# A change to a kernel

A Trainium2 kernel in raw Bass. Each change is traced through the code before it is run; then its result is given, and at the end why.

## The inputs

From the reference program:

~~~python
kernel_name = 'mk_xattn_ffn_d1_seqx_r8_43a415'
~~~

The reference program's inputs, by name, type and shape:

~~~text
x: float32 [128, 64, 128]
ctx_1024: float32 [128, 64, 128]
L0_xattn_Wq: float32 [128, 128]
L0_xattn_bq: float32 [128]
L0_xattn_Wk: float32 [128, 128]
L0_xattn_bk: float32 [128]
L0_xattn_Wv: float32 [128, 128]
L0_xattn_bv: float32 [128]
L0_xattn_Wo: float32 [128, 128]
L0_xattn_bo: float32 [128]
L0_ffn_Wr: float32 [8, 128]
L0_ffn_br: float32 [8]
L0_ffn_W1: float32 [8, 512, 128]
L0_ffn_b1: float32 [8, 512]
L0_ffn_W2: float32 [8, 128, 512]
L0_ffn_b2: float32 [8, 128]
~~~

## The kernel

This version passes the check below. Parts that the changes do not touch are left out, as marked.

~~~python
import concourse.bass as bass
from concourse import mybir
from contextlib import ExitStack
import numpy as np
P = 128
D = 128
SEQ = 64
BATCH = 128
TOK = BATCH * SEQ
NT = TOK // P
GT = 4
NG = NT // GT
GW = GT * P
H = 16
DK = D // H
HP = H // 2
E = 8
# ... lines 18 to 20 left out
NB = TOK // P + E - 1
PADS = NB - TOK // P
ROWS = E * CAP + PADS * P
ST = 8
NS = NT // ST
RR = 8
ID, MU, RS = D, D + 1, D + 2
RW = D + 4
# ... lines 29 to 36 stand in the diff
    c = np.zeros((P, C_END), np.float32)
    p = np.arange(P)
# ... lines 39 to 48 stand in the diff
    c[:, C_BLK:C_BLK + NB] = np.arange(NB)
    c[:, C_EPS] = EPS
    c[:, C_1H:C_1H + ST] = 1.5
    pad = np.zeros((P, RW), np.float32)
# ... lines 53 to 73 stand in the diff
        self.it, self.r, self.ring = it, r, ring
        self.n = it * ring + r
    def back(self, k):
        q, r = divmod(self.r - k, self.ring)
        return Step(self.it + q if q else self.it, r, self.ring)
    def turn(self, k):
        return self.it * (self.ring // k) + self.r // k + 1
    def batch(self, m):
        if self.r != m % ST:
# ... lines 83 to 90 stand in the diff
def steps(eng, first, last, ring, body, peel=0, tail=0):
    lo = -(-max(first, peel) // ring)
    hi = (last - tail) // ring
    for n in range(first, lo * ring):
        body(Step(n // ring, n % ring, ring))
    if hi - lo > 1:
        with eng.Fori(lo, hi) as it:
            for r in range(ring):
                body(Step(it, r, ring))
    else:
# ... lines 101 to 106 stand in the diff
    x_v = x.rearrange("(t p) d -> p t d", p=P)
    rows = nc.dram_tensor("rows", (ROWS, RW), f32).ap()
    ctx = ExitStack()
    with ctx:
        def sb(name, *shape, dt=f32):
            return ctx.enter_context(nc.sbuf_tensor(name, list(shape), dt))
        def sem(name):
            return ctx.enter_context(nc.semaphore(name))
        def sems(name, n):
            return [sem(f"{name}{i}") for i in range(n)]
        X = sb("X", P, NT, RW)
        BIG = sb("BIG", P, 3 * TOK)
        QT = BIG[:, 0:TOK]
        KT = BIG[:, TOK:2 * TOK]
        V = BIG[:, 2 * TOK:3 * TOK]
        C = sb("C", P, C_END)
        ident = C[:, C_ID:C_ID + P]
        W = sb("W", P, W_END)
        WQ, WK, WV, WO, BV = (W[:, a:a + D] for a in (W_Q, W_K, W_V, W_O, W_BV))
# ... lines 126 to 148 stand in the diff
        PT = sb("PT", P, 2, HP, P)
        XN = SB[:].rearrange("p r (t d) -> p (r t) d", d=D)[:, 0:2 * GT, :].rearrange("p (r t) d -> p r t d", r=2)
# ... lines 151 to 157 stand in the diff
            v = BIG[:, at:at + n]
            if len(shape) == 2:
                v = v.rearrange("p (a b) -> p a b", a=shape[0])
            if len(shape) == 3:
                v = v.rearrange("p (a b c) -> p a b c", a=shape[0], b=shape[1])
            return v, at + n
        at = 0
        PADR, at = big(at, RW)
        CMP, at = big(at, NB * E)
        TE, at = big(at, 6, E)
        TB, at = big(at, 4, NB)
        TABI, at = big(at, 2, NB)
        TABI = TABI[0:1].bitcast(i32)
        WE, at = big(at, E, WEW)
        RT, at = big(at, RR, RW)
        RN, at = big(at, 4, P)
        XT, at = big(at, 2, P)
        km = KM[:].rearrange("p r h k -> p (r h k)")
        W2 = km[:, 0:E * F].rearrange("p (e c d) -> p e c d", e=E, c=FC)
        WS = km[:, E * F:E * F + 4 * WEW].rearrange("p (r f) -> p r f", r=4)
        HT = SB[:, 0, :].rearrange("p (r f) -> p r f", r=2)
# ... lines 179 to 183 left out
        PS = ctx.enter_context(nc.psum_tensor("PS", [P, 8 * 512], f32))
        def bank(k, n=1):
            return PS[:, 512 * k:512 * (k + n)]
        con_in, w_in, ids_in, w2_in = sem("con_in"), sem("w_in"), sem("ids_in"), sem("w2_in")
        x_in, ct_in = sems("x_in", 4), sems("ct_in", 4)
        stat_done, mv_done, sd_done, rstd_done, xn_done = (sem(n) for n in ("stat_done", "mv_done", "sd_done", "rstd_done", "xn_done"))
        xt_done, xnt_ready = sem("xt_done"), sem("xnt_ready")
        q_done, k_done, v_done = sem("q_done"), sem("k_done"), sem("v_done")
# ... lines 192 to 205 stand in the diff
            sem(n) for n in ("lgp_done", "lg_ready", "top_done", "eq_done", "pref_done", "best_done", "hot_done"))
# ... lines 207 to 221 stand in the diff
            def load_group(s):
                def go(before):
                    if before:
                        sp.wait_ge(stat_done, s.n - 3)
                    sp.dma_start(X[:, bass.ds(s.n * GT, GT), 0:D], x_v[:, bass.ds(s.n * GT, GT), :]).then_inc(x_in[s.r], 16)
                    if isinstance(s.n, int) and s.n == 0:
                        sp.dma_start(C[:], con).then_inc(con_in, 16)
                        sp.dma_start(W[:], wts).then_inc(w_in, 16)
                        sp.dma_start(IDS[:], ids).then_inc(ids_in, 16)
                    if before:
                        sp.wait_ge(v_done, s.n - 3)
                        sp.wait_ge(k_done, s.n - 3)
                    sp.dma_start(CT[:, s.r, :], ctxT[:, bass.ds(s.n * GW, GW)]).then_inc(ct_in[s.r], 16)
                go(not isinstance(s.n, int) or s.n >= 4)
            steps(sp, 0, NG, 4, load_group, peel=4)
            sp.wait_ge(zeroed, 2)
            def spread(s):
                sp.wait_ge(q_kept, s.n + 1)
                sp.sem_inc(spread_go, 1)
# ... lines 241 to 247 stand in the diff
                        sp.dma_start(KM[own, s.r, j, :], KT[own, at]).then_inc(km_in[s.r], 16)
            steps(sp, 0, NG, 2, spread, peel=2)
            sp.wait_ge(s_done, NT)
# ... lines 251 to 257 stand in the diff
            sp.wait_ge(padr_in, 16)
            for k in range(PADS):
                sp.dma_start(rows[E * CAP + k * P:E * CAP + (k + 1) * P, :], PADR[:]).then_inc(pads_out, 16)
            sp.wait_ge(cnt_ready, 1)
            for e in range(E):
                end = sp.value_load(CNTI[0:1, e:e + 1], min_val=0, max_val=ROWS - P)
                sp.dma_start(rows[bass.ds(end, P), :], PADR[:]).then_inc(pads_out, 16)
            sp.wait_ge(tab_ready, 1)
            sp.wait_ge(pads_out, 16 * (PADS + E))
            def load_block(s):
                whole = not isinstance(s.n, int)
# ... lines 269 to 277 left out
        def _(pool):
# ... lines 279 to 293 left out
            def newton(j, first, last):
                for k in range(first, last):
                    turn, part = divmod(k, 4)
# ... lines 297 to 300 left out
                    elif part == 2:
                        op = nc.gpsimd.tensor_tensor(YY[:], C[:, C_1H:C_1H + ST], YY[:], ALU.subtract)
                    else:
                        end = Y[:] if turn < INV_STEPS // 4 - 1 else X[:, bass.ds(j * ST, ST), RS]
                        op = nc.gpsimd.tensor_tensor(end, YY[:], Y[:], ALU.mult)
# ... lines 306 to 319 stand in the diff
                if j is not None:
                    pool.wait_ge(dest_done, j + 1)
                    for q in range(4):
                        need(pool, routed[q], 16 * (ST // 4) * j)
                    pool.sem_inc(sent, 1)
                    nc.gpsimd.tensor_copy(DESTI[:], DEST[:]).then_inc(desti_done, 1)
                    pool.wait_ge(desti_done, j + 1)
                    pool.sem_inc(sent, 1)
# ... lines 328 to 331 left out
                j = s.batch(M_INV[1])
                if j is not None:
                    newton(j, 6, INV_STEPS)
# ... lines 335 to 347 stand in the diff
                nc.gpsimd.indirect_dma_start(
                    out=out, out_offset=bass.IndirectOffsetOnAxis(ap=RT[:, s.r, ID:ID + 1].bitcast(i32), axis=0),
                    in_=YO[:, s.r, :], in_offset=None, bounds_check=last_token, oob_is_err=False).then_inc(y_out[s.r], 16)
            steps(pool, 0, NB, RR, home)
            for r in range(RR):
                pool.wait_ge(y_out[r], 16 * len(range(r, NB, RR)))
        @block.scalar
        def _(act):
            act.wait_ge(con_in, 16)
            def root(n, dst, src, slots, mv, sd, rstd):
                need(act, rstd, n + 1 - slots)
                act.wait_ge(mv, n + 1)
                nc.scalar.activation(dst, src, ACT.Sqrt, bias=C[:, C_EPS:C_EPS + 1]).then_inc(sd, 1)
            def keep(t):
                whole = not isinstance(t.n, int)
# ... lines 363 to 369 left out
                nc.scalar.copy(XNT[:, s.r, :], bank(s.r)).then_inc(xnt_ready, 1)
# ... lines 371 to 373 left out
                nc.scalar.activation(KT[:, bass.ds(s.n * GW, GW)], bank(4 + s.r), ACT.Identity, bias=BQK[:, 1:2]).then_inc(k_kept, 1)
                act.wait_ge(v_done, s.n + 1)
                nc.scalar.copy(V[:, bass.ds(s.n * GW, GW)], bank(6 + s.r)).then_inc(v_kept, 1)
                act.wait_ge(q_done, s.n + 1)
# ... lines 378 to 417 stand in the diff
                whole = not isinstance(s.n, int)
                if whole or 1 <= s.n < NB + 1:
                    b = s.back(1)
                    act.wait_ge(bx_done, b.n + 1)
                    need(act, h_done, b.n - 1)
                    nc.scalar.copy(XT[:, b.r % 2, :], bank(b.r % 2)[:, 0:P]).then_inc(bxt_ready, 1)
                if whole or s.n < NB:
# ... lines 425 to 427 left out
                    nc.scalar.copy(WS[:, s.r % 4, :], WE[:, bass.ds(ex, 1), :].rearrange("p e f -> p (e f)")).then_inc(ws_ready, 1)
                if whole or s.n >= 2:
                    b = s.back(2)
                    act.wait_ge(hb_done, b.n + 1)
                    nc.scalar.activation(HT[:, b.r % 2, :], HT[:, b.r % 2, :], ACT.Relu).then_inc(h_ready, 1)
# ... lines 433 to 439 stand in the diff
                nc.vector.tensor_tensor(ms[:, 1, :], v0, v1, ALU.add)
                nc.vector.tensor_tensor(ms[:, 2, :], m0, m1, ALU.subtract).then_inc(half, 1)
# ... lines 442 to 449 stand in the diff
            def inverse(n, inv, root, sd, rstd, done):
                need(dve, done, n)
                dve.wait_ge(sd, n + 1)
                nc.vector.reciprocal(inv, root).then_inc(rstd, 1)
# ... lines 454 to 456 left out
            def stage1(s):
                whole = not isinstance(s.n, int)
                if whole or s.n < NG:
                    dve.wait_ge(x_in[s.r], 16 * (s.it + 1))
                    xg = X[:, bass.ds(s.n * GT, GT), 0:D]
                    need(dve, half_done, s.n)
                    for t in range(GT):
                        last = nc.vector.bn_stats(STAT[:, t, :], xg[:, t, :])
# ... lines 465 to 471 stand in the diff
                    xb = X[:, bass.ds(b.n * GT, GT), 0:D]
                    inverse(b.n, RSTD[:], SD[:, b.r % 2, :], sd_done, rstd_done, xn_done)
                    for t in range(GT):
                        last = normalise(XN[:, b.r % 2, t, :], xb[:, t, :], MV[:, b.r % 2, 0, t:t + 1], RSTD[:, t:t + 1])
                    last.then_inc(xn_done, 1)
                if not whole and s.n == 1:
# ... lines 478 to 483 stand in the diff
            nc.vector.tensor_copy(BASE[:], C[:, C_BASE:C_BASE + E]).then_inc(base_carry, 1)
            def stage3_early(s):
                j = s.batch(M_TOP)
                if j is not None:
                    need(dve, dest_done, j)
# ... lines 489 to 495 stand in the diff
                    dve.wait_ge(lg_ready, j + 1)
                    nc.vector.tensor_reduce(TOP[:], LG[:], axis=AX.X, op=ALU.max).then_inc(top_done, 1)
                    dve.wait_ge(top_done, j + 1)
                    nc.vector.tensor_tensor(PREF[:], LG[:], TOP[:].unsqueeze(2).to_broadcast([P, ST, E]), ALU.is_ge).then_inc(eq_done, 1)
                j = s.batch(M_HOT)
                if j is not None:
                    dve.wait_ge(eq_done, j + 1)
                    nc.vector.tensor_tensor(LG[:], PREF[:], C[:, C_PREF:C_PREF + E].unsqueeze(1).to_broadcast([P, ST, E]), ALU.mult).then_inc(pref_done, 1)
                    dve.wait_ge(pref_done, j + 1)
                    nc.vector.tensor_reduce(TOP[:], LG[:], axis=AX.X, op=ALU.max).then_inc(best_done, 1)
# ... lines 506 to 510 left out
                if j is not None:
                    dve.wait_ge(rank_done, j + 1)
# ... lines 513 to 515 left out
                    nc.vector.tensor_tensor(POS[:], bank(7)[:, RK:RK + (ST + 1) * E].rearrange("p (t e) -> p t e", e=E),
                                            BASE[:].unsqueeze(1).to_broadcast([P, ST + 1, E]), ALU.add).then_inc(pos_done, 1)
                    dve.wait_ge(pos_done, j + 1)
                    nc.vector.tensor_copy(BASE[:], POS[:, ST, :]).then_inc(base_carry, 1)
                    nc.vector.tensor_tensor(LG[:], POS[:, 0:ST, :], HOT[:, 0:ST, :], ALU.mult).then_inc(posm_done, 1)
                    dve.wait_ge(posm_done, j + 1)
# ... lines 522 to 554 stand in the diff
                    j = s.batch(M_BN + t)
                    if j is not None:
                        if isinstance(s.n, int):
                            dve.wait_ge(x1_done, j * ST + t + 1)
                        x1 = X[:, bass.ds(j * ST + t, 1), 0:D].rearrange("p a d -> p (a d)")
                        nc.vector.bn_stats(STAT2[:, t, :], x1).then_inc(stat2, 1)
# ... lines 561 to 568 stand in the diff
                    nc.vector.tensor_scalar(VAR2[:], VAR2[:], EPS, None, ALU.add).then_inc(seed_step, 1)
                    dve.wait_ge(seed_step, 4 * j + 1)
                    nc.vector.tensor_scalar(YY[:].bitcast(i32), VAR2[:].bitcast(i32), 1, None, ALU.logical_shift_right).then_inc(seed_step, 1)
                    dve.wait_ge(seed_step, 4 * j + 2)
                    nc.vector.tensor_scalar(Y[:].bitcast(i32), YY[:].bitcast(i32), -1.0, float(0x5f3759df), ALU.mult, ALU.add).then_inc(seed_step, 1)
                    dve.wait_ge(seed_step, 4 * j + 3)
# ... lines 575 to 583 stand in the diff
            nc.vector.tensor_copy(CNTI[:], BASE[0:1, :]).then_inc(cnt_ready, 1)
            made = [0]
            def link(ins):
# ... lines 587 to 613 left out
            def ffn(s):
                whole = not isinstance(s.n, int)
# ... lines 616 to 620 left out
                if whole or 2 <= s.n < NB + 2:
# ... lines 622 to 624 left out
                    nc.vector.tensor_tensor(HT[:, b.r % 2, :].rearrange("p (c t) -> p c t", c=FC),
                                            bank(2 + b.r % 2).rearrange("p (c t) -> p c t", c=FC),
                                            WS[:, b.r % 4, F:F + FC].unsqueeze(2).to_broadcast([P, FC, P]),
                                            ALU.add).then_inc(hb_done, 1)
                if whole or s.n >= 3:
# ... lines 630 to 632 left out
                    nc.vector.tensor_tensor(YO[:, b.r, :], bank(4 + b.r % 2)[:, 0:D],
                                            WS[:, b.r % 4, F + FC:WEW], ALU.add).then_inc(yx_done, 1)
                    dve.wait_ge(yx_done, b.n + 1)
                    nc.vector.tensor_tensor(YO[:, b.r, :], YO[:, b.r, :], RT[:, b.r, 0:D], ALU.add).then_inc(yo_ready, 1)
            steps(dve, 0, NB + 3, RR, ffn, peel=RR, tail=3)
        @block.tensor
        def _(pe):
# ... lines 640 to 645 stand in the diff
                nc.tensor.matmul(bank(4 + s.r % 2), WK, CT[:, s.r, :], start=True, stop=True).then_inc(k_done, 1)
                pe.wait_ge(xn_done, s.n + 1)
                need(pe, xnt_ready, s.n - 1)
                for t in range(GT):
                    last = nc.tensor.transpose(bank(s.r % 2)[:, t * P:(t + 1) * P], XN[:, s.r % 2, t, :], ident)
                last.then_inc(xt_done, 1)
# ... lines 652 to 657 stand in the diff
                        last = nc.tensor.matmul(bank(6 + s.r % 2)[h, b * SEQ:(b + 1) * SEQ], CT[:, s.r, b * SEQ:(b + 1) * SEQ],
                                                WV[:, h], start=True, stop=True)
                last.then_inc(v_done, 1)
                pe.wait_ge(xnt_ready, s.n + 1)
                need(pe, q_kept, s.n - 1)
                nc.tensor.matmul(bank(2 + s.r % 2), WQ, XNT[:, s.r % 2, :], start=True, stop=True).then_inc(q_done, 1)
# ... lines 664 to 742 stand in the diff
                    sums = bank(7)[:, RK:RK + (ST + 1) * E]
                    nc.tensor.matmul(sums, COUNT[:, 0, :], HOT[:].rearrange("p t e -> p (t e)"), start=True, stop=False)
                    for t in range(ST):
# ... lines 746 to 755 stand in the diff
                pe.wait_ge(rn_done, s.n + 1)
                need(pe, bxt_ready, s.n - 1)
                nc.tensor.transpose(bank(s.r % 2)[:, 0:P], RN[:, s.r % 4, :], ident).then_inc(bx_done, 1)
            def ffn(s):
                whole = not isinstance(s.n, int)
# ... lines 761 to 764 left out
                if whole or 1 <= s.n < NB + 1:
# ... lines 766 to 769 left out
                    for c in range(FC):
                        last = nc.tensor.matmul(bank(2 + b.r % 2)[:, c * P:(c + 1) * P], WS[:, b.r % 4, c * P:(c + 1) * P],
# ... lines 772 to 777 left out
                if whole or s.n >= 2:
# ... lines 779 to 781 left out
                    for c in range(FC):
                        w = W2[:, bass.ds(ex, 1), c, :].rearrange("p a d -> p (a d)")
                        last = nc.tensor.matmul(bank(4 + b.r % 2)[:, 0:D], HT[:, b.r % 2, c * P:(c + 1) * P], w,
# ... lines 785 to 816 left out
~~~

## The check

Each version is built for the chip and then run in the instruction-level simulator with its race detector on. The run must end, and the outputs must be finite and agree with the reference within bounds. A version can fail by a data race, a semaphore race, a deadlock, NaN or inf, wrong values, a read of memory that it has not written, or a refusal by the build. The simulator fills memory that was never written with NaN and refuses most reads of bytes that still belong to an earlier tile.

## Change 1, to the kernel above

~~~diff
--- before.py
+++ after.py
@@ -29,8 +29,8 @@
 WEW = F + FC + D
 EPS = 1e-5
 SCALE = float(1.0 / np.sqrt(np.float32(DK)))
-C_ID, C_TRI, C_ONE, C_OB, C_PREF, C_BASE, C_LIM, C_BLK, C_EPS, C_1H, C_END = np.cumsum(
-    [0, P, P, P, 2 * 32, E, E, NT, NB, 1, ST]).tolist()
+C_ID, C_TRI, C_ONE, C_OWN, C_DEN, C_SEL, C_PREF, C_BASE, C_LIM, C_BLK, C_EPS, C_1H, C_END = np.cumsum(
+    [0, P, P, P, 2 * DK, GT * 64, GT * P, E, E, NT, NB, 1, ST]).tolist()
 (W_Q, W_K, W_V, W_BQ, W_BK, W_O, W_BV, W_BO, W_R, W_BR, W_END) = np.cumsum(
     [0, D, D, D, 1, 1, D, P, D, E, E]).tolist()
 def constants():
@@ -39,10 +39,14 @@
     c[:, C_ID:C_ID + P] = np.eye(P)
     c[:, C_TRI:C_TRI + P] = p[:, None] < p[None, :]
     c[:, C_ONE:C_ONE + P] = 1
-    for s in range(2):
-        for r in range(2):
-            a = C_OB + 32 * s + 16 * s + DK * r
-            c[SEQ * r:SEQ * r + SEQ, a:a + DK] = 1
+    for r in range(2):
+        half = slice(SEQ * r, SEQ * r + SEQ)
+        c[half, C_OWN + DK * r:C_OWN + DK * (r + 1)] = 1
+        for t in range(GT):
+            for z in range(2):
+                c[half, C_DEN + 64 * t + 32 * z + 16 * z + DK * r + t:C_DEN + 64 * t + 32 * z + 16 * z + DK * (r + 1):GT] = 1
+    for t in range(GT):
+        c[:, C_SEL + P * t:C_SEL + P * (t + 1)] = (p[:, None] // DK == p[None, :] // DK) & (p[:, None] % DK == t)
     c[:, C_PREF:C_PREF + E] = E - np.arange(E)
     c[:, C_BASE:C_BASE + E] = CAP * np.arange(E)
     c[:, C_LIM:C_LIM + NT] = P * np.arange(NT)
@@ -53,21 +57,22 @@
     pad[:, ID] = np.full(P, TOK, np.int32).view(np.float32)
     ids = np.ascontiguousarray(np.arange(TOK, dtype=np.int32).reshape(NT, P).T)
     return c, pad, ids
-M_BN = 4
-M_MOM = 11
-M_INV = (15, 16)
-M_SEED = 12
-M_CEN = 14
-M_TR = 16
-M_LG = 17
-M_TOP = 22
-M_HOT = 23
-M_RANK = 23
-M_POS = 24
+L_RD = 6
+L_MUL = 7
+L_X1 = 8
+M_BN = L_X1 + 1
+M_MOM = M_BN + ST - 1
+M_SEED = 17
+M_INV = (18, 19)
+M_TR = L_X1 + 2
+M_LG = M_TR + 1
+M_TOP = 20
+M_HOT = 21
+M_RANK = 21
+M_POS = 22
+M_OUT = 22
 INV_STEPS = 12
-M_XR = 24
-M_OUT = M_XR + 3
-RK = 2 * P + ST * E
+RK = 2 * P + 2 * ST * E
 STEPS = NT - ST + M_OUT + ST // 2
 class Step:
     def __init__(self, it, r, ring):
@@ -83,8 +88,6 @@
             return None
         j = self.it - m // ST if m >= ST else self.it
         return None if isinstance(j, int) and not 0 <= j < NS else j
-    def last_batch(self, m):
-        return isinstance(self.it, int) and self.batch(m) == NS - 1
 def need(eng, sem, value):
     if not isinstance(value, int) or value > 0:
         eng.wait_ge(sem, value)
@@ -101,6 +104,9 @@
         hi = lo
     for n in range(hi * ring, last):
         body(Step(n // ring, n % ring, ring))
+def each_step(body):
+    for n in range(STEPS):
+        body(Step(n // ST, n % ST, ST))
 def build(nc, x, ctxT, wts, we, w2, con, pad, ids, out):
     f32, i32 = mybir.dt.float32, mybir.dt.int32
     ALU, ACT, AX = mybir.AluOpType, mybir.ActivationFunctionType, mybir.AxisListType
@@ -126,23 +132,20 @@
         BO = W[:, W_BO:W_BO + D]
         BQK = W[:, W_BQ:W_BQ + 2]
         WR, BR = W[:, W_R:W_R + E], W[:, W_BR:W_BR + E]
-        XC = sb("XC", P, ST, D)
         X1T = sb("X1T", P, 4, 2, P)
         STAT2, MS2 = sb("STAT2", P, ST, 6), sb("MS2", P, 4, ST)
-        MINUS, VAR2 = sb("MINUS", P, ST), sb("VAR2", P, ST)
+        VAR2 = sb("VAR2", P, ST)
         HALF, Y, YY = sb("HALF", P, ST), sb("Y", P, ST), sb("YY", P, ST)
         LG, PREF = sb("LG", P, ST, E), sb("PREF", P, ST, E)
         TOP = sb("TOP", P, ST)
         HOT = sb("HOT", P, ST + 1, E, dt=mybir.dt.bfloat16)
         COUNT = sb("COUNT", P, 2, P, dt=mybir.dt.bfloat16)
-        XR = sb("XR", P, 4, RW)
         BASE = sb("BASE", P, E)
         POS = sb("POS", P, ST + 1, E)
         DEST = sb("DEST", P, ST)
         STAT, MS = sb("STAT", P, GT, 6), sb("MS", P, 4, GT)
         MV = sb("MV", P, 2, 2, GT)
         SD, RSTD = sb("SD", P, 2, GT), sb("RSTD", P, GT)
-        QS = sb("QS", P, 2, GW)
         KM = sb("KM", P, 2, HP, GW)
         SB = sb("SB", P, 2, H * SEQ)
         MX = sb("MX", P, 2, H)
@@ -151,7 +154,8 @@
         XNT = SB[:, 1, :].rearrange("p (r w) -> p r w", r=2)
         CT = PT[:].rearrange("p r (k a) d -> p (r k) (a d)", k=2)
         VP = sb("VP", P, 2, 2, HP, 32)
-        RD = sb("RD", P, P)
+        NUM = sb("NUM", P, 8, P)
+        RD = sb("RD", P, 2, P)
         OT = sb("OT", P, 2, P)
         def big(at, *shape):
             n = int(np.prod(shape))
@@ -192,14 +196,15 @@
         q_kept, k_kept, v_kept = sem("q_kept"), sem("k_kept"), sem("v_kept")
         bo_mm, bo_ready, xb_done = sem("bo_mm"), sem("bo_ready"), sem("xb_done")
         zeroed = sem("zeroed")
-        qs_in, km_in = sems("qs_in", 2), sems("km_in", 2)
+        km_in = sems("km_in", 2)
         vp_done = sem("vp_done")
         s_done, mx_done, sub_done, exp_done = (sem(n) for n in ("s_done", "mx_done", "sub_done", "exp_done"))
         pt_done, pt_ready, od_done, rd_done, ot_ready = (sem(n) for n in ("pt_done", "pt_ready", "od_done", "rd_done", "ot_ready"))
         wo_done, x1_done = sem("wo_done"), sem("x1_done")
-        scores_go, spread_go = sem("scores_go"), sem("spread_go")
+        spread_go = sem("spread_go")
         half_done, gap_done, half2, gap2 = (sem(n) for n in ("half_done", "gap_done", "half2", "gap2"))
-        stat2, mv2, inv_step, xc_done, scaled = (sem(n) for n in ("stat2", "mv2", "inv_step", "xc_done", "scaled"))
+        stat2, mv2, inv_step, scaled = (sem(n) for n in ("stat2", "mv2", "inv_step", "scaled"))
+        num_kept, rdx_done, wr_mm, wr_ready = (sem(n) for n in ("num_kept", "rdx_done", "wr_mm", "wr_ready"))
         seed_step = sem("seed_step")
         id_done, xt2_done, x1t_ready = (sem(n) for n in ("id_done", "xt2_done", "x1t_ready"))
         lgp_done, lg_ready, top_done, eq_done, pref_done, best_done, hot_done = (
@@ -207,15 +212,13 @@
         rank_done, zero_row, pos_done, posm_done, dest_done, desti_done = (
             sem(n) for n in ("rank_done", "zero_row", "pos_done", "posm_done", "dest_done", "desti_done"))
         base_carry = sem("base_carry")
-        routed, sent, xr_ready = sems("routed", 4), sem("sent"), sem("xr_ready")
+        routed, sent = sems("routed", 4), sem("sent")
         padr_in, pads_out = sem("padr_in"), sem("pads_out")
         cnt_ready, tab_step, tab_ready = sem("cnt_ready"), sem("tab_step"), sem("tab_ready")
         rt_in, ws_ready, y_out = sems("rt_in", RR), sem("ws_ready"), sems("y_out", RR)
         we_in, rn_done = sem("we_in"), sem("rn_done")
         bx_done, bxt_ready, h_done, hb_done, h_ready = (sem(n) for n in ("bx_done", "bxt_ready", "h_done", "hb_done", "h_ready"))
         y_done, yx_done, yo_ready = sem("y_done"), sem("yx_done"), sem("yo_ready")
-        def tr_bank(j, i):
-            return i if isinstance(j, int) and j == NS - 1 else 7
         block = ctx.enter_context(nc.Block())
         @block.sync
         def _(sp):
@@ -241,7 +244,6 @@
                 need(sp, s_done, GT * (s.n - 1))
                 sp.sem_inc(spread_go, 1)
                 at = bass.ds(s.n * GW, GW)
-                sp.dma_start(QS[:, s.r, :], QT[:, at]).then_inc(qs_in[s.r], 16)
                 for g in range(2):
                     for j in range(HP):
                         own = slice(SEQ * g + DK * j, SEQ * g + DK * (j + 1))
@@ -251,7 +253,6 @@
             sp.dma_start(W2, w2).then_inc(w2_in, 16)
             sp.wait_ge(vp_done, NT)
             for r in range(2):
-                sp.wait_ge(qs_in[r], 16 * (NG // 2))
                 sp.wait_ge(km_in[r], 16 * H * (NG // 2))
             sp.dma_start(PADR[:], pad).then_inc(padr_in, 16)
             sp.dma_start(WE[:], we).then_inc(we_in, 16)
@@ -306,14 +307,13 @@
                     op.then_inc(inv_step, 1)
                     pool.wait_ge(inv_step, INV_STEPS * j + k + 1)
             def masks(s):
-                whole = not isinstance(s.n, int)
-                if whole or 3 <= s.n < NT + 3:
-                    t = s.back(3)
+                if s.n < NT:
+                    t = s
                     need(pool, od_done, t.n - 1)
                     for z in range(2):
                         dst = VP[:, t.r % 2].rearrange("p b (c z) m -> p (b c) z m", z=2)[:, :, z, 16 * z:16 * z + 16].rearrange("p g (r w) -> p g r w", w=DK)
                         v = V[:, bass.ds(t.n * P, P)].rearrange("p (g z w) -> p g z w", z=2, w=DK)[:, :, z, :].unsqueeze(2).to_broadcast([P, 8, 2, DK])
-                        own = C[:, C_OB:C_OB + 16].rearrange("p (r w) -> p r w", w=DK).unsqueeze(1).to_broadcast([P, 8, 2, DK])
+                        own = C[:, C_OWN:C_OWN + 2 * DK].rearrange("p (r w) -> p r w", w=DK).unsqueeze(1).to_broadcast([P, 8, 2, DK])
                         last = nc.gpsimd.tensor_tensor(dst, v, own, ALU.mult)
                     last.then_inc(vp_done, 1)
                 j = s.batch(M_OUT)
@@ -335,13 +335,12 @@
                 for t in range(ST):
                     j = s.batch(M_OUT + t // 2)
                     if j is not None:
-                        pool.wait_ge(xr_ready, j * ST + t + 1)
                         pool.sem_inc(sent, 1)
                         nc.gpsimd.indirect_dma_start(
                             out=rows, out_offset=bass.IndirectOffsetOnAxis(ap=DESTI[:, t:t + 1], axis=0),
-                            in_=XR[:, t % 4, :], in_offset=None,
+                            in_=X[:, j * ST + t, :], in_offset=None,
                             bounds_check=last_row, oob_is_err=False).then_inc(routed[t % 4], 16)
-            steps(pool, 0, STEPS, ST, masks, peel=32, tail=STEPS - NT)
+            each_step(masks)
             def home(s):
                 pool.wait_ge(yo_ready, s.n + 1)
                 pool.sem_inc(sent, 1)
@@ -378,40 +377,27 @@
                 nc.scalar.activation(QT[:, bass.ds(s.n * GW, GW)], bank(2 + s.r), ACT.Identity, bias=BQK[:, 0:1]).then_inc(q_kept, 1)
             steps(act, 0, NG + 1, 2, keep, peel=4, tail=1)
             def softmax(s):
-                whole = not isinstance(s.n, int)
+                n = s.n
+                if 3 <= n < NT + 3:
+                    act.wait_ge(od_done, n - 2)
+                    need(act, ot_ready, n - 10)
+                    nc.scalar.copy(NUM[:, (n - 3) % 8, :], bank(6)[:, P * ((n - 3) % 2):P * ((n - 3) % 2) + P]).then_inc(num_kept, 1)
+                if 1 <= n < NT + 1:
+                    act.wait_ge(pt_done, 2 * (n - 1) + 1)
+                    nc.scalar.copy(PT[:, (n - 1) % 2, 0:4, :].rearrange("p a b -> p (a b)"), bank(4)).then_inc(pt_ready, 1)
                 for i in range(4):
-                    j = s.batch(M_CEN + i)
-                    if j is not None:
-                        act.wait_ge(mv2, j + 1)
-                        need(act, xt2_done, 4 * j - 3 + i)
-                        for t in (2 * i, 2 * i + 1):
-                            last = nc.scalar.activation(XC[:, t, :], X[:, bass.ds(j * ST + t, 1), 0:D].rearrange("p a d -> p (a d)"),
-                                                        ACT.Identity, bias=MINUS[:, t:t + 1])
-                        last.then_inc(xc_done, 1)
-                for i in range(4):
-                    all_now, alone = s.last_batch(M_TR + 1), s.last_batch(M_TR + 1 + i)
-                    j = NS - 1 if all_now else None if alone else s.batch(M_TR + 1 + i)
+                    j = s.batch(M_TR + 2 * i)
                     if j is not None:
                         act.wait_ge(xt2_done, 4 * j + i + 1)
                         need(act, lgp_done, 4 * j - 3 + i)
-                        nc.scalar.copy(X1T[:, i].rearrange("p t d -> p (t d)"), bank(tr_bank(j, i))[:, 0:2 * P]).then_inc(x1t_ready, 1)
-                for t in range(ST):
-                    j = s.batch(M_XR + t // 2)
-                    if j is not None:
-                        turn = 2 * j + t // 4
-                        need(act, routed[t % 4], 16 * turn)
-                        act.wait_ge(inv_step, INV_STEPS * (j + 1))
-                        nc.scalar.copy(XR[:, t % 4, :], X[:, bass.ds(j * ST + t, 1), :].rearrange("p a w -> p (a w)")).then_inc(xr_ready, 1)
-                if whole or 1 <= s.n < NT + 1:
-                    b = s.back(1)
-                    need(act, od_done, b.n - 1)
-                    for half in range(2):
-                        act.wait_ge(pt_done, 2 * b.n + half + 1)
-                        nc.scalar.copy(PT[:, b.r % 2, 4 * half:4 * half + 4, :].rearrange("p a b -> p (a b)"), bank(4 + half)).then_inc(pt_ready, 1)
-                if whole or s.n < NT:
-                    act.wait_ge(sub_done, s.n + 1)
-                    nc.scalar.activation(SB[:, s.r % 2, :], SB[:, s.r % 2, :], ACT.Exp, scale=SCALE).then_inc(exp_done, 1)
-            steps(act, 0, STEPS, ST, softmax, peel=32, tail=STEPS - NT)
+                        nc.scalar.copy(X1T[:, i].rearrange("p t d -> p (t d)"), bank(6)[:, 2 * P:4 * P]).then_inc(x1t_ready, 1)
+                if 1 <= n < NT + 1:
+                    act.wait_ge(pt_done, 2 * (n - 1) + 2)
+                    nc.scalar.copy(PT[:, (n - 1) % 2, 4:8, :].rearrange("p a b -> p (a b)"), bank(4)).then_inc(pt_ready, 1)
+                if n < NT:
+                    act.wait_ge(sub_done, n + 1)
+                    nc.scalar.activation(SB[:, n % 2, :], SB[:, n % 2, :], ACT.Exp, scale=SCALE).then_inc(exp_done, 1)
+            each_step(softmax)
             act.wait_ge(we_in, 16)
             act.wait_ge(tab_ready, 1)
             def ffn(s):
@@ -433,7 +419,7 @@
             steps(act, 0, NB + 2, RR, ffn, peel=RR, tail=2)
         @block.vector
         def _(dve):
-            def moments(n, st, ms, mean, minus, var, half, gap, mv, var_read):
+            def moments(n, st, ms, mean, var, half, gap, mv, var_read):
                 m0, m1, v0, v1 = (st[:, :, k] for k in (1, 4, 2, 5))
                 need(dve, mv, n)
                 nc.vector.tensor_tensor(ms[:, 0, :], m0, m1, ALU.add)
@@ -442,8 +428,6 @@
                 dve.wait_ge(half, n + 1)
                 need(dve, *var_read)
                 nc.vector.tensor_scalar(mean, ms[:, 0, :], 0.5, None, ALU.mult)
-                if minus is not None:
-                    nc.vector.tensor_scalar(minus, ms[:, 0, :], -0.5, None, ALU.mult)
                 nc.vector.scalar_tensor_tensor(ms[:, 3, :], ms[:, 2, :], 0.25, ms[:, 2, :], ALU.mult, ALU.mult).then_inc(gap, 1)
                 dve.wait_ge(gap, n + 1)
                 nc.vector.scalar_tensor_tensor(var, ms[:, 1, :], 1.0 / D, ms[:, 3, :], ALU.mult, ALU.add).then_inc(mv, 1)
@@ -465,7 +449,7 @@
                     last.then_inc(stat_done, 1)
                     dve.wait_ge(stat_done, s.n + 1)
                     need(dve, xn_done, s.n - 1)
-                    moments(s.n, STAT, MS, MV[:, s.r % 2, 0, :], None, MV[:, s.r % 2, 1, :], half_done, gap_done, mv_done, (sd_done, s.n - 1))
+                    moments(s.n, STAT, MS, MV[:, s.r % 2, 0, :], MV[:, s.r % 2, 1, :], half_done, gap_done, mv_done, (sd_done, s.n - 1))
                 if whole or 1 <= s.n < NG + 1:
                     b = s.back(1)
                     need(dve, xt_done, b.n - 1)
@@ -478,6 +462,8 @@
                     dve.wait_ge(w_in, 16)
                     dve.wait_ge(bo_mm, 1)
                     nc.vector.tensor_tensor(BO, bank(7)[:, 0:D], BO, ALU.add).then_inc(bo_ready, 1)
+                    dve.wait_ge(wr_mm, 1)
+                    nc.vector.scalar_tensor_tensor(WR, bank(7)[:, D:D + E], -1.0 / D, WR, ALU.mult, ALU.add).then_inc(wr_ready, 1)
             steps(dve, 0, NG + 1, 4, stage1, peel=4, tail=1)
             nc.vector.memset(HOT[:, ST, :], 0.0).then_inc(zero_row, 1)
             nc.vector.tensor_copy(COUNT[:].rearrange("p a b -> p (a b)"), C[:, C_TRI:C_TRI + 2 * P]).then_inc(zero_row, 1)
@@ -489,7 +475,7 @@
                     need(dve, hot_done, j)
                     dve.wait_ge(lgp_done, 4 * j + 4)
                     dve.wait_ge(inv_step, INV_STEPS * (j + 1))
-                    nc.vector.tensor_tensor(PREF[:], bank(7)[:, 2 * P:2 * P + ST * E].rearrange("p (t e) -> p t e", e=E),
+                    nc.vector.tensor_tensor(PREF[:], bank(7)[:, 2 * P + ST * E * (j % 2):2 * P + ST * E * (j % 2 + 1)].rearrange("p (t e) -> p t e", e=E),
                                             X[:, bass.ds(j * ST, ST), RS:RS + 1].to_broadcast([P, ST, E]), ALU.mult).then_inc(scaled, 1)
                     dve.wait_ge(scaled, j + 1)
                     nc.vector.tensor_tensor(LG[:], PREF[:], BR.unsqueeze(1).to_broadcast([P, ST, E]), ALU.add).then_inc(lg_ready, 1)
@@ -522,33 +508,37 @@
                     need(dve, desti_done, j)
                     nc.vector.tensor_reduce(DEST[:], LG[:], axis=AX.X, op=ALU.add).then_inc(dest_done, 1)
             def stage2(s):
-                whole = not isinstance(s.n, int)
+                n = s.n
                 stage3_early(s)
-                if whole or s.n < NT:
-                    sc = bank(2 * (s.r % 2), 2).rearrange("p (h k) -> p h k", h=H)
-                    need(dve, sub_done, s.n - 1)
-                    dve.wait_ge(s_done, s.n + 1)
-                    nc.vector.tensor_reduce(MX[:, s.r % 2, :], sc, axis=AX.X, op=ALU.max).then_inc(mx_done, 1)
-                if whole or 3 <= s.n < NT + 3:
-                    b = s.back(3)
-                    dve.wait_ge(wo_done, b.n + 1)
-                    xt = X[:, bass.ds(b.n, 1), 0:D].rearrange("p a d -> p (a d)")
-                    nc.vector.tensor_tensor(xt, bank(6)[:, 0:128], xt, ALU.add).then_inc(x1_done, 1)
-                if whole or s.n < NT:
-                    dve.wait_ge(mx_done, s.n + 1)
-                    need(dve, pt_done, 2 * (s.n - 1))
-                    nc.vector.tensor_tensor(SB[:, s.r % 2].rearrange("p (h k) -> p h k", h=H), sc,
-                                            MX[:, s.r % 2, :].unsqueeze(2).to_broadcast([P, H, SEQ]), ALU.subtract).then_inc(sub_done, 1)
-                if whole or 2 <= s.n < NT + 2:
-                    b = s.back(2)
-                    need(dve, ot_ready, b.n)
-                    if whole:
-                        dve.wait_ge(x1_done, s.n - 3)
-                    dve.wait_ge(od_done, b.n + 1)
-                    nc.vector.reciprocal(RD[:], bank(6)[:, 128:256]).then_inc(rd_done, 1)
-                    dve.wait_ge(rd_done, b.n + 1)
-                    need(dve, wo_done, b.n - 1)
-                    nc.vector.tensor_tensor(OT[:, b.r % 2, :], bank(6)[:, 0:128], RD[:], ALU.mult).then_inc(ot_ready, 1)
+                sc = bank(2 * (n % 2), 2).rearrange("p (h k) -> p h k", h=H)
+                if n < NT:
+                    dve.wait_ge(s_done, n + 1)
+                    nc.vector.tensor_reduce(MX[:, n % 2, :], sc, axis=AX.X, op=ALU.max).then_inc(mx_done, 1)
+                g, late = divmod(n - L_RD, GT)
+                if late == 0 and 0 <= g < NG:
+                    dve.wait_ge(od_done, GT * g + GT)
+                    nc.vector.reciprocal(RD[:, g % 2, :], bank(5)[:, P * (g % 2):P * (g % 2) + P]).then_inc(rd_done, 1)
+                if n < NT:
+                    dve.wait_ge(mx_done, n + 1)
+                    need(dve, pt_done, 2 * (n - 1))
+                    nc.vector.tensor_tensor(SB[:, n % 2].rearrange("p (h k) -> p h k", h=H), sc,
+                                            MX[:, n % 2, :].unsqueeze(2).to_broadcast([P, H, SEQ]), ALU.subtract).then_inc(sub_done, 1)
+                need(dve, rdx_done, min(n - L_MUL + 1, NT))
+                need(dve, wo_done, min(n - L_X1 + 1, NT))
+                for i in range(4):
+                    j = s.batch(M_LG + 2 * i)
+                    if j is not None:
+                        dve.wait_ge(lgp_done, 4 * j + i + 1)
+                j = s.batch(M_RANK)
+                if j is not None:
+                    dve.wait_ge(rank_done, j + 1)
+                m = n - L_MUL
+                if 0 <= m < NT:
+                    dve.wait_ge(num_kept, m + 1)
+                    nc.vector.tensor_tensor(OT[:, m % 2, :], bank(7)[:, 0:P], NUM[:, m % 8, :], ALU.mult).then_inc(ot_ready, 1)
+                m = n - L_X1
+                if 0 <= m < NT:
+                    nc.vector.tensor_tensor(X[:, m, 0:D], bank(7)[:, P:2 * P], X[:, m, 0:D], ALU.add).then_inc(x1_done, 1)
                 stage3_late(s)
             def stage3_late(s):
                 for t in range(ST):
@@ -561,8 +551,7 @@
                 j = s.batch(M_MOM)
                 if j is not None:
                     dve.wait_ge(stat2, ST * j + ST)
-                    need(dve, xc_done, 4 * j)
-                    moments(j, STAT2, MS2, X[:, bass.ds(j * ST, ST), MU], MINUS[:], VAR2[:], half2, gap2, mv2, (inv_step, INV_STEPS * j))
+                    moments(j, STAT2, MS2, X[:, bass.ds(j * ST, ST), MU], VAR2[:], half2, gap2, mv2, (inv_step, INV_STEPS * j))
                 j = s.batch(M_SEED)
                 if j is not None:
                     dve.wait_ge(mv2, j + 1)
@@ -575,9 +564,8 @@
                     nc.vector.tensor_scalar(HALF[:], VAR2[:], 0.5, None, ALU.mult).then_inc(seed_step, 1)
                     dve.wait_ge(seed_step, 4 * j + 4)
             dve.wait_ge(xb_done, NG)
-            steps(dve, 0, STEPS, ST, stage2, peel=32, tail=STEPS - NT)
+            each_step(stage2)
             for r in range(2):
-                dve.wait_ge(qs_in[r], 16 * (NG // 2))
                 dve.wait_ge(km_in[r], 16 * H * (NG // 2))
             dve.wait_ge(vp_done, NT)
             dve.wait_ge(base_carry, NS + 1)
@@ -640,6 +628,8 @@
             pe.wait_ge(con_in, 16)
             pe.wait_ge(w_in, 16)
             nc.tensor.matmul(bank(7)[:, 0:D], BV, WO, start=True, stop=True).then_inc(bo_mm, 1)
+            pe.wait_ge(bo_ready, 1)
+            nc.tensor.matmul(bank(7)[:, D:D + E], C[:, C_ONE:C_ONE + P], WR, start=True, stop=True).then_inc(wr_mm, 1)
             def stage1(s):
                 pe.wait_ge(ct_in[s.r], 16 * (s.it + 1))
                 need(pe, k_kept, s.n - 1)
@@ -652,6 +642,7 @@
                 need(pe, v_kept, s.n - 1)
                 if isinstance(s.n, int) and s.n == 1:
                     pe.wait_ge(bo_ready, 1)
+                    pe.wait_ge(wr_ready, 1)
                 for b in range(2 * GT):
                     for r in range(2):
                         h = slice(SEQ * r, SEQ * r + SEQ)
@@ -664,79 +655,57 @@
             steps(pe, 0, NG, 4, stage1, peel=4)
             pe.wait_ge(q_kept, NG)
             pe.wait_ge(v_kept, NG)
-            ob = C[:, C_OB:C_OB + 64].rearrange("p (s m) -> p s m", s=2)
-            def feature_major(j, i):
-                pe.wait_ge(xc_done, 4 * j + i + 1)
-                for t in range(2):
-                    last = nc.tensor.transpose(bank(tr_bank(j, i))[:, t * P:(t + 1) * P], XC[:, 2 * i + t, :], ident)
-                last.then_inc(xt2_done, 1)
-            def project(b):
-                pe.wait_ge(ot_ready, b.n + 1)
-                nc.tensor.matmul(bank(6)[:, 0:128], OT[:, b.r % 2, :], WO, start=True, stop=True).then_inc(wo_done, 1)
+            ones = C[:, C_DEN:C_DEN + 64 * GT].rearrange("p (t z m) -> p t z m", t=GT, z=2)
+            def transposes(n, half):
+                for i in range(4):
+                    hp = 4 * half + i
+                    last = nc.tensor.transpose(bank(4)[:, i * P:(i + 1) * P], SB[:, n % 2, hp * P:(hp + 1) * P], ident)
+                last.then_inc(pt_done, 1)
             def stage2(s):
-                whole = not isinstance(s.n, int)
-                if whole or s.n < NT:
-                    slot, t = s.r // GT, s.r % GT
+                n = s.n
+                if n < NT:
+                    grp, t = divmod(n, GT)
                     if t == 0:
-                        pe.wait_ge(qs_in[slot], 16 * (s.it + 1))
-                        pe.wait_ge(km_in[slot], 16 * H * (s.it + 1))
-                    need(pe, sub_done, s.n - 1)
-                    pe.sem_inc(scores_go, 1)
+                        pe.wait_ge(km_in[grp % 2], 16 * H * (grp // 2 + 1))
+                    need(pe, sub_done, n - 1)
                     for g in range(2):
                         for b in range(2):
-                            tok = slice(t * P + SEQ * b, t * P + SEQ * (b + 1))
                             rows_g = slice(SEQ * g, SEQ * (g + 1))
-                            last = nc.tensor.matmul(bank(2 * (s.r % 2) + g)[SEQ * b:SEQ * (b + 1), :], QS[rows_g, slot, tok],
-                                                    KM[rows_g, slot, :, tok], start=True, stop=True)
+                            last = nc.tensor.matmul(bank(2 * (n % 2) + g)[SEQ * b:SEQ * (b + 1), :],
+                                                    QT[rows_g, n * P + SEQ * b:n * P + SEQ * (b + 1)],
+                                                    KM[rows_g, grp % 2, :, t * P + SEQ * b:t * P + SEQ * (b + 1)],
+                                                    start=True, stop=True)
                     last.then_inc(s_done, 1)
-                if whole or 3 <= s.n < NT + 3:
-                    project(s.back(3))
-                if whole or 1 <= s.n < NT + 1:
-                    b1 = s.back(1)
-                    pe.wait_ge(exp_done, b1.n + 1)
-                    need(pe, pt_ready, 2 * b1.n)
-                    for half in range(2):
-                        for hp in range(4 * half, 4 * half + 4):
-                            last = nc.tensor.transpose(bank(4, 2)[:, hp * P:(hp + 1) * P], SB[:, b1.r % 2, hp * P:(hp + 1) * P], ident)
-                        last.then_inc(pt_done, 1)
-                if whole or 2 <= s.n < NT + 2:
-                    b2 = s.back(2)
-                    pe.wait_ge(pt_ready, 2 * b2.n + 2)
-                    pe.wait_ge(vp_done, b2.n + 1)
-                    need(pe, x1_done, b2.n)
-                    for b in range(2):
-                        for z in range(2):
-                            for c in range(4):
-                                nc.tensor.matmul(bank(6)[32 * c:32 * c + 32, SEQ * b:SEQ * b + SEQ],
-                                                 VP[:, b2.r % 2, b, 2 * c + z, :], PT[:, b2.r % 2, 2 * c + z, SEQ * b:SEQ * b + SEQ],
-                                                 start=z == 0, stop=z == 1)
-                    for z in range(2):
-                        for c in range(4):
-                            last = nc.tensor.matmul(bank(6)[32 * c:32 * c + 32, P:2 * P], ob[:, z, :],
-                                                    PT[:, b2.r % 2, 2 * c + z, :], start=z == 0, stop=z == 1)
-                    last.then_inc(od_done, 1)
+                m = n - 1
+                if 0 <= m < NT:
+                    pe.wait_ge(exp_done, m + 1)
+                    need(pe, pt_ready, 2 * m)
+                    transposes(m, 0)
+                need(pe, x1_done, min(n - L_X1, NT))
+                need(pe, ot_ready, min(n - L_MUL, NT))
+                j = s.batch(M_TOP)
+                if j is not None:
+                    pe.wait_ge(scaled, j + 1)
+                j = s.batch(M_POS)
+                if j is not None:
+                    pe.wait_ge(pos_done, j + 1)
+                m = n - L_MUL
+                if 0 <= m < NT:
+                    g, t = divmod(m, GT)
+                    pe.wait_ge(rd_done, g + 1)
+                    nc.tensor.matmul(bank(7)[:, 0:P], C[:, C_SEL + P * t:C_SEL + P * (t + 1)], RD[:, g % 2, :],
+                                     start=True, stop=True).then_inc(rdx_done, 1)
+                m = n - L_X1
+                if 0 <= m < NT:
+                    nc.tensor.matmul(bank(7)[:, P:2 * P], OT[:, m % 2, :], WO, start=True, stop=True).then_inc(wo_done, 1)
                 for i in range(4):
-                    j = s.batch(M_LG + i)
+                    j = s.batch(M_LG + 2 * i)
                     if j is not None:
                         pe.wait_ge(x1t_ready, 4 * j + i + 1)
-                        if i == 0:
-                            need(pe, pos_done, j)
                         for t in range(2):
-                            at = 2 * P + (2 * i + t) * E
+                            at = 2 * P + (ST * (j % 2) + 2 * i + t) * E
                             last = nc.tensor.matmul(bank(7)[:, at:at + E], X1T[:, i, t, :], WR, start=True, stop=True)
                         last.then_inc(lgp_done, 1)
-                for i in range(4):
-                    j = s.batch(M_TR + i)
-                    if j is None or s.last_batch(M_TR + i):
-                        continue
-                    need(pe, x1t_ready, 4 * j + i)
-                    if i == 0:
-                        need(pe, pos_done, j)
-                    feature_major(j, i)
-                if s.last_batch(M_TR):
-                    pe.wait_ge(sub_done, NT)
-                    for i in range(4):
-                        feature_major(NS - 1, i)
                 j = s.batch(M_RANK)
                 if j is not None:
                     pe.wait_ge(hot_done, j + 1)
@@ -746,10 +715,46 @@
                         last = nc.tensor.matmul(sums[:, (t + 1) * E:].rearrange("p (t e) -> p t e", e=E), COUNT[:, 1, :],
                                                 HOT[:, t:t + 1, :].to_broadcast([P, ST - t, E]), start=False, stop=t == ST - 1)
                     last.then_inc(rank_done, 1)
+                turned = 0
+                for i in range(4):
+                    j = s.batch(M_TR + 2 * i)
+                    if j is not None:
+                        need(pe, num_kept, min(n - 2, NT))
+                        for t in range(2):
+                            last = nc.tensor.transpose(bank(6)[:, (2 + t) * P:(3 + t) * P], X[:, j * ST + 2 * i + t, 0:D], ident)
+                        last.then_inc(xt2_done, 1)
+                        turned = 4 * j + i + 1
+                m = n - 1
+                if 0 <= m < NT:
+                    pe.wait_ge(pt_ready, 2 * m + 1)
+                    transposes(m, 1)
+                m = n - 2
+                if 0 <= m < NT:
+                    pe.wait_ge(pt_ready, 2 * m + 2)
+                    pe.wait_ge(vp_done, m + 1)
+                    need(pe, num_kept, m)
+                    need(pe, x1t_ready, turned)
+                    for b in range(2):
+                        for z in range(2):
+                            for c in range(4):
+                                at = P * (m % 2) + SEQ * b
+                                nc.tensor.matmul(bank(6)[32 * c:32 * c + 32, at:at + SEQ],
+                                                 VP[:, m % 2, b, 2 * c + z, :], PT[:, m % 2, 2 * c + z, SEQ * b:SEQ * b + SEQ],
+                                                 start=z == 0, stop=z == 1)
+                    g, t = divmod(m, GT)
+                    if t == 0:
+                        need(pe, rd_done, g)
+                    at = P * (g % 2)
+                    for z in range(2):
+                        for c in range(4):
+                            last = nc.tensor.matmul(bank(5)[32 * c:32 * c + 32, at:at + P], ones[:, t, z, :],
+                                                    PT[:, m % 2, 2 * c + z, :], start=t == 0 and z == 0, stop=t == GT - 1 and z == 1)
+                    last.then_inc(od_done, 1)
             pe.wait_ge(zero_row, 2)
-            steps(pe, 0, STEPS, ST, stage2, peel=24, tail=STEPS - NT)
+            each_step(stage2)
             pe.wait_ge(sub_done, NT)
             pe.wait_ge(pt_ready, 2 * NT)
+            pe.wait_ge(rd_done, NG)
             pe.wait_ge(w2_in, 16)
             pe.wait_ge(tab_ready, 1)
             def transpose_rows(s):
~~~

### Trace

Step 1. Hunks in order.
- Constants: C_OB becomes C_OWN (16), C_DEN (256), C_SEL (512); the tile C grows by 720 floats.
- New schedule L_RD/L_MUL/L_X1 and M_*; RK moves to 384; `last_batch` goes; `each_step` unrolls STEPS steps.
- SBUF: XC, MINUS, XR, QS go; NUM is new; RD doubles.
- Semaphores: qs_in, scores_go, xc_done, xr_ready go; num_kept, rdx_done, wr_mm, wr_ready come.
- SP: no QS copies. Pool: masks run 3 steps earlier; the scatter reads X directly.
- ACT: NUM copy; both PT halves from bank 4; X1T from bank 6.
- DVE: WR correction, grouped reciprocal in bank 5, OT and x1 from bank 7.
- PE: extra WR matmul, QT read in place, regrouped banks 4 to 7.

Step 2. Space. Added bytes: 2880 + 4096 + 512 = 7488. Removed: 4096 (QS) + 4096 (XC) + 2112 (XR) + 32 = 10336. The total shrinks. Bank 7 ends at 384 + 72 = 456 of 512 floats.

Step 3. Does the new WR step deadlock? PE issues bo_mm, then `pe.wait_ge(bo_ready, 1)` before any stage1. DVE issues bo_ready in stage1(1), after `inverse(0)`, which needs sd_done 1. That comes from ACT's first root, which needs mv_done 1 only. XN for b=0 has `need(dve, xt_done, -1)`, so nothing waits on PE there. DVE then waits wr_mm, PE supplies it, and wr_ready precedes PE's V write to bank 7 at s.n == 1. PE read WR before DVE rewrites it. The value is W minus its column mean, so uncentred x1 times WR equals (x1 - mean) times the old WR. Bank 7 has PSUM in0 only and WR from SBUF: legal operands.

Step 4. QT in place. Who overwrites it? PADR and the tables overlay BIG from 0. SP has `sp.wait_ge(s_done, NT)` before loading PADR; DVE has itself waited s_done up to 64 inside stage2. PE waited `q_kept, NG` before reading. Closed.

Step 5. Denominators. For tile t, ones puts a 1 at m = 16z + 8r + t and +4. Over t = 0..3 all eight rows of each head become positive, so the reciprocal is finite. SEL picks row p%8 == t in each group of 8 and spreads it: the right denominator for that tile.
Flags: start only at t==0, z==0 per quadrant c. The skill's PSUM page says a first matmul clears bits over bank and quadrant, without touching data. Group g at P*(g%2) is complete before group g+1 starts, and nothing else writes bank 5 in stage 2, so the sums survive.

Step 6. Bank 5 reader against writer. The reciprocal of g is at step 4g+6 after od_done 4g+4. PE reaches group g+1, t=0 in the same step, with `need(pe, rd_done, g)`, g there being g+1. First: g=0 needs none. Last: g=15 at step 66 waits od_done 64; PE ends with `pe.wait_ge(rd_done, NG)`. RD slot reuse at step 4g+14 follows the step 4g+13 wait for rdx_done 4g+7, above the 4g+4 needed.

Step 7. Bank 4, both halves. Half 0 of m waits pt_ready 2m; half 1 waits 2m+1, so ACT has read before each overwrite. PT slot (n-1)%2 was read by tile n-3; ACT's NUM copy waited od_done n-2 just before. SB overwrite for tile n waits pt_done 2(n-1). Closed.

Step 8. Bank 6. PE's transposes at even steps wait num_kept n-2, tiles to n-3, all the OD written so far. OD then waits num_kept m and `x1t_ready, turned`. Is there a gap in the tail, where no OD follows? At step 66 transposes i=0 of j=7 are written; step 68 writes the same columns. Step 67 is M_LG+0 = 56+11 and holds `pe.wait_ge(x1t_ready, 4 * j + i + 1)`. That closes it. The transposes' X input: at 8j+10+2i PE has waited x1_done 8j+2i+2, which includes tile 2i+1.

Step 9. Bank 7, the densest. In step n PE first waits x1_done n-8 and ot_ready n-7, which are DVE's reads of step n-1. At M_TOP it waits scaled, at M_POS pos_done: the early DVE reads. DVE, before its OT read, waits rdx_done n-6, wo_done n-7, and lgp or rank_done of this very step, so all four kinds of PE write are finished. Sample n=20: PE waits x1_done 12, ot_ready 13, scaled 1; DVE waits rdx_done 14, wo_done 13. Sample n=77 (last rank): waits clamp to 64; hot_done 8 comes from DVE's early part and rank_done 8 is awaited after. Logits of batch j+1 start at 8j+19 before PREF of j at 8j+20; `ST * E * (j % 2)` gives them other columns.

Step 10. Cycles. DVE step 20 early needs pool newton through step 19, which needs od_done 18 from PE step 19; PE step 19 needs nothing from DVE step 20. Pool step 22 waits dest_done 1, from DVE's early part of step 22. ACT step n waits xt2_done of PE step n, whose waits on DVE go back to DVE step n-1 or DVE's early part, and whose num_kept wait is met by the NUM copy that ACT issues earlier in step n. Exp n follows sub n, needing pt_done 2(n-1) from PE step n-1. No cycle appears.

Step 11. NUM slot: `need(act, ot_ready, n - 10)` covers tile n-11, the previous occupant of (n-3)%8. OT slot m%2: wo_done n-7 covers m-1. VP: `od_done, n-1` covers tile n-2.

Step 12. Scatter from X. RS is written by pool at step 19 with its own inv_step waits; MU and x1 precede dest_done on DVE. Nobody writes X rows afterwards. Without XR, two DMAs (t and t+4) can share routed[q]. The skill's DMA page warns that a partial count proves nothing; the visible wait is `16 * (ST // 4) * j`, the total of all issued, so it is unambiguous, and DESTI is rewritten only after it. The writers of column ID and the final routed waits are in left-out lines. XR already copied all RW columns, so no new bytes are consumed.

Step 13. Statistics: x1 of tile 8j+t is at step 8j+t+8, bn at 8j+9+t, moments at 8j+16 after bn of t=7, seed 17, newton 18 and 19. STAT2 slot 0 is rewritten at 8j+17. Last scatter: 56+25 = 81, and STEPS = 82.

Step 14. Weighing. No fault was found in the printed lines. What remains is the unseen ordering of V and ID for the pool, and routing flips from uncentred rounding, which is small in fp32. The riskiest new access is bank 7, shared by four PE writers and DVE; it is closed by `need(pe, x1_done, min(n - L_X1, NT))` with its ot_ready partner, and by DVE's rdx/wo/lgp/rank waits. The version is expected to pass.

Verdict before the run: it passes the check (chance of passing: 82 in 100).

### Result

The version passed the check. It also gave the right result on a Trainium2 chip.

## Why change 1 passed

A near version failed with a data race:

~~~text
PsumBankConflict: PSUM bank conflict (core 0): DVE READ(PS) and the earlier PE WRITE(PS) both use PSUM bank 7, partitions 0-31, and nothing orders them: the earlier instruction is PE instruction #597 and engine DVE is only synchronized with PE instructions through #596.
Prior Instruction I-5667 :  PE Matmult out=[dt.float32@PS_set+3712:[[4096, 128], [1, 128]]] in=[dt.float32@W_set+386:[[786, 128], [1, 128]], dt.float32@OT_set:[[256, 128], [1, 128]]] start_tensor_calc=True stop_tensor_calc=True tile_size=(128, 128) tile_position=(0, 0)  update:S[wo_done]++1
[cut]
~~~

From that version to this one (the hunks that bear on the fault; 3 others are left out):

~~~diff
--- before.py
+++ after.py
@@ -524,13 +524,19 @@
                     nc.vector.tensor_tensor(SB[:, n % 2].rearrange("p (h k) -> p h k", h=H), sc,
                                             MX[:, n % 2, :].unsqueeze(2).to_broadcast([P, H, SEQ]), ALU.subtract).then_inc(sub_done, 1)
+                need(dve, rdx_done, min(n - L_MUL + 1, NT))
+                need(dve, wo_done, min(n - L_X1 + 1, NT))
+                for i in range(4):
+                    j = s.batch(M_LG + 2 * i)
+                    if j is not None:
+                        dve.wait_ge(lgp_done, 4 * j + i + 1)
+                j = s.batch(M_RANK)
+                if j is not None:
+                    dve.wait_ge(rank_done, j + 1)
                 m = n - L_MUL
                 if 0 <= m < NT:
-                    dve.wait_ge(rdx_done, m + 1)
                     dve.wait_ge(num_kept, m + 1)
-                    need(dve, wo_done, m - 1)
                     nc.vector.tensor_tensor(OT[:, m % 2, :], bank(7)[:, 0:P], NUM[:, m % 8, :], ALU.mult).then_inc(ot_ready, 1)
                 m = n - L_X1
                 if 0 <= m < NT:
-                    dve.wait_ge(wo_done, m + 1)
                     nc.vector.tensor_tensor(X[:, m, 0:D], bank(7)[:, P:2 * P], X[:, m, 0:D], ALU.add).then_inc(x1_done, 1)
                 stage3_late(s)
~~~

Bank 7 was the easiest place to break. PE writes the spread denominators to columns 0-127, the projection to 128-255, then logits and rank sums. DVE reads the same bank for `OT`, for x1 and in the early batch work. The PSUM page guards by bank and quadrant, so disjoint columns do not help.

In step n PE issues the `rdx_done` matmul, then the `wo_done` matmul. The near version's `OT` read, with m = n - 7, waited for `rdx_done, m + 1` but only `wo_done, m - 1`, which is n - 8. This step's projection reaches n - 7. The message names that projection: output +3712 = 7*512 + 128, update `wo_done`, DVE synchronized only through #596. The reader is likely the `OT` multiply, since the printed part of the message does not name its instruction.

Now `need(dve, wo_done, min(n - L_X1 + 1, NT))`, with the `rdx_done`, `lgp_done` and `rank_done` waits, precedes both late reads. In the other direction PE waits for `x1_done` n - 8 and `ot_ready` n - 7, then `scaled` or `pos_done`.

The parity columns fix a separate hazard. Batch j+1's first logits come at step 8j+19, before batch j's `PREF` read at 8j+20. That overwrite was not run separately.

The trace in hindsight. The forecast was right. Step 9 decided it: it found bank 7 the densest place and closed both directions, and its parity check covers the second hazard. Recounted: n=20 gives 12 and 13 for PE, 14 and 13 for DVE; bank 7 ends at 456; 10336 bytes are removed and 7488 added, so the space shrinks. Step 3 rested on left-out lines for where ACT's first root stands, step 9 for the `hot_done` increment, and step 12 for the writers of `ID` and the final routed waits. The pass settles these for the simulator; the separate chip run gave the right result too.

To carry over. When several PE results and DVE reads share one PSUM bank, check before each read that every PE write which may already be issued there is waited for, not just the columns read, and that PE's next writes wait for that read.
